# A change to a kernel

A Trainium2 kernel in Tile. Each change is traced through the code before it is run; then its result is given, and at the end why.

## The reference

~~~python
import numpy as np
import jax
import jax.numpy as jnp
def _softmax(x, axis=-1):
    return jax.nn.softmax(x, axis=axis)
def _gelu(x):
    return jax.nn.gelu(x, approximate=True)
def _silu(x):
    return jax.nn.silu(x)
def _sigmoid(x):
    return jax.nn.sigmoid(x)
def _layernorm(x, axis=-1, eps=1e-05):
    m = jnp.mean(x, axis=axis, keepdims=True)
    v = jnp.var(x, axis=axis, keepdims=True)
    return (x - m) / jnp.sqrt(v + eps)
def _scatter_add(tgt, idx, src, axis=0):
    return tgt.at[idx].add(src)
def _segment_sum(src, seg, n):
    return jax.ops.segment_sum(src, seg, n)
kernel_name = 'mk_sandwich_d1_jaxref_r4_343e3b'
def setup_inputs(seed: int=0):
    np.random.seed(seed)
    _w = jnp.asarray
    def _L0_attn_setup():
        import jax, jax.numpy as jnp
        import numpy as np
        H = 16
        G = 4
        THETA = 10000.0
        def _rope(x, cos, sin):
            x0 = x[..., ::2]
            x1 = x[..., 1::2]
            r0 = x0 * cos - x1 * sin
            r1 = x0 * sin + x1 * cos
            return jnp.stack([r0, r1], axis=-1).reshape(x.shape)
        key = jax.random.key(seed)
        ks = jax.random.split(key, 5)
        B, S, D = (2, 512, 256)
        return {'x': jax.random.normal(ks[0], (B, S, D), jnp.float32), 'Wq': jax.random.normal(ks[1], (D, D), jnp.float32) * 0.02, 'Wk': jax.random.normal(ks[2], (D, D // G), jnp.float32) * 0.02, 'Wv': jax.random.normal(ks[3], (D, D // G), jnp.float32) * 0.02, 'Wo': jax.random.normal(ks[4], (D, D), jnp.float32) * 0.02}
    _L0_attn_in = _L0_attn_setup()
    def _L0_ffn_setup():
        import jax, jax.numpy as jnp
        import numpy as np
        THRESH_FACTOR = 0.7
        def ternary_quantize(w):
            delta = THRESH_FACTOR * jnp.mean(jnp.abs(w))
            return jnp.where(w > delta, 1.0, jnp.where(w < -delta, -1.0, 0.0)).astype(w.dtype)
        key = jax.random.key(seed)
        k1, k2, k3 = jax.random.split(key, 3)
        B, S, D_IN, D_OUT = (8, 1024, 256, 256)
        inp = {'input': jax.random.normal(k1, (B, S, D_IN), dtype=jnp.float32), 'weight': jax.random.normal(k2, (D_OUT, D_IN), dtype=jnp.float32) * (1.0 / np.sqrt(D_IN)), 'alpha': jnp.ones((1,), dtype=jnp.float32), 'bias': jax.random.normal(k3, (D_OUT,), dtype=jnp.float32) * (1.0 / np.sqrt(D_IN))}
        return inp
    _L0_ffn_in = _L0_ffn_setup()
    _d = {'L0_attn_x': _L0_attn_in['x'], 'L0_attn_Wq': _L0_attn_in['Wq'], 'L0_attn_Wk': _L0_attn_in['Wk'], 'L0_attn_Wv': _L0_attn_in['Wv'], 'L0_attn_Wo': _L0_attn_in['Wo'], 'L0_ffn_weight': _L0_ffn_in['weight'], 'L0_ffn_alpha': _L0_ffn_in['alpha'], 'L0_ffn_bias': _L0_ffn_in['bias']}
    _x0 = _d['L0_attn_x']
    _d['L0_attn_x'] = jax.random.normal(jax.random.fold_in(jax.random.key(seed), 1), (8, 1024, 256), dtype=_x0.dtype)
    del _x0
    return _d
def reference(L0_attn_x, L0_attn_Wq, L0_attn_Wk, L0_attn_Wv, L0_attn_Wo, L0_ffn_weight, L0_ffn_alpha, L0_ffn_bias):
    def _L0_attn_ref(x, Wq, Wk, Wv, Wo):
        import jax, jax.numpy as jnp
        import numpy as np
        H = 16
        G = 4
        THETA = 10000.0
        def _rope(x, cos, sin):
            x0 = x[..., ::2]
            x1 = x[..., 1::2]
            r0 = x0 * cos - x1 * sin
            r1 = x0 * sin + x1 * cos
            return jnp.stack([r0, r1], axis=-1).reshape(x.shape)
        B, S, D = x.shape
        hd = D // H
        Hkv = H // G
        q = x @ Wq
        k = x @ Wk
        v = x @ Wv
        k = jnp.repeat(k.reshape(B, S, Hkv, hd), G, axis=2)
        v = jnp.repeat(v.reshape(B, S, Hkv, hd), G, axis=2)
        inv = 1.0 / THETA ** (jnp.arange(0, D, 2, dtype=jnp.float32) / D)
        ang = jnp.arange(S, dtype=jnp.float32)[:, None] * inv[None, :]
        q = _rope(q, jnp.cos(ang)[None], jnp.sin(ang)[None])
        angk = ang[:, :hd // 2]
        k = _rope(k, jnp.cos(angk)[None, :, None, :], jnp.sin(angk)[None, :, None, :])
        q = q.reshape(B, S, H, hd).transpose(0, 2, 1, 3)
        k = k.transpose(0, 2, 1, 3)
        v = v.transpose(0, 2, 1, 3)
        scores = jnp.einsum('bhqd,bhkd->bhqk', q, k) / jnp.sqrt(jnp.float32(D))
        p = jax.nn.softmax(scores, axis=-1)
        o = jnp.einsum('bhqk,bhkd->bhqd', p, v)
        o = o.transpose(0, 2, 1, 3).reshape(B, S, D)
        return o @ Wo
    def _L0_ffn_ref(input, weight, alpha, bias):
        import jax, jax.numpy as jnp
        import numpy as np
        THRESH_FACTOR = 0.7
        def ternary_quantize(w):
            delta = THRESH_FACTOR * jnp.mean(jnp.abs(w))
            return jnp.where(w > delta, 1.0, jnp.where(w < -delta, -1.0, 0.0)).astype(w.dtype)
        w_ternary = ternary_quantize(weight)
        w_eff = w_ternary * alpha
        out = jnp.einsum('bsd,od->bso', input, w_eff) + bias
        return out
    x = L0_attn_x
    x = x + _layernorm(_L0_attn_ref(_layernorm(x, axis=-1), L0_attn_Wq, L0_attn_Wk, L0_attn_Wv, L0_attn_Wo), axis=-1)
    x = x + _layernorm(_L0_ffn_ref(_layernorm(x, axis=-1), L0_ffn_weight, L0_ffn_alpha, L0_ffn_bias), axis=-1)
    return x
_drawn_inputs = setup_inputs
def setup_inputs(seed=0):
    import zlib
    import numpy as np
    out = dict(_drawn_inputs(seed))
    spreads = {}
    factors = {'L0_attn_Wq': 3.738, 'L0_attn_Wk': 3.697, 'L0_ffn_bias': 8.0}
    for name, (base, spread) in spreads.items():
        noise = np.random.default_rng([zlib.crc32(name.encode()), seed]).standard_normal(out[name].shape)
        drawn = base * np.exp(spread * noise) if base else spread * noise
        out[name] = jnp.asarray(drawn.astype(out[name].dtype))
    for name, factor in factors.items():
        out[name] = (out[name] * factor).astype(out[name].dtype)
    return out
~~~

## The kernel

This version passes the check below. Parts that the changes do not touch are left out, as marked.

~~~python
from contextlib import ExitStack
import concourse.bass as bass
import concourse.tile as tile
from concourse import mybir
from concourse.masks import make_identity
from concourse._compat import with_exitstack
F32 = mybir.dt.float32
F32R = mybir.dt.float32r
AF = mybir.ActivationFunctionType
ALU = mybir.AluOpType
AX = mybir.AxisListType
PSUM = bass.MemoryType.PSUM
DRAM = bass.MemoryType.DRAM
P = 128
H = 16
HKV = 4
G = H // HKV
HD = 16
UT = 4
UQ = UT * P
# ... lines 21 to 23 left out
def kernel_body(
    ctx: ExitStack,
# ... lines 26 to 40 left out
    out: bass.AP,
):
    nc = tc.nc
    B, S, D = x.shape
    DK = HKV * HD
    ROT = D + DK
    QKV = ROT + DK
    ND = D // P
    NK = S // P
    UPB = S // UQ
    NU = B * UPB
    NROW = 3 * HD
    SPU = G * NK
    NSTEP = NU * SPU
    LEAD, START = 13, 10
    const = ctx.enter_context(tc.tile_pool(name="const", bufs=1))
    xp = ctx.enter_context(tc.tile_pool(name="xp", bufs=2))
# ... lines 58 to 69 stand in the diff
        t = xp.tile([P, UT, D], F32, tag=tag, name=f"{tag}_{u}", bufs=bufs)
        src = x[b, half * UQ : (half + 1) * UQ, :].rearrange("(t p) d -> p t d", p=P)
        for ts in (slice(0, 2), slice(2, 4)) if u == 0 else (slice(0, 4),):
            nc.sync.dma_start(out=t[:, ts, :], in_=src[:, ts, :])
        return t
    x_sb = {0: load_x(0, "x", 2)}
    ident = const.tile([P, P], F32, name="ident")
    make_identity(nc, ident)
    mhalf = const.tile([P, 2], F32, name="mhalf")
    nc.gpsimd.memset(mhalf, -0.5)
    fill = const.tile([32, 2, P], F32, name="fill")
    for i, value in enumerate((0.0, -1.0)):
        nc.gpsimd.memset(fill[:, i, :], value)
    ident_r = const.tile([P, P], F32R, name="ident_r")
    nc.scalar.copy(ident_r, ident)
    wqkv = tailp.tile([P, ND, QKV], F32, tag="hl0", name="wqkv")
    for src, lo, n in ((w_q, 0, D), (w_k, D, DK), (w_v, ROT, DK)):
        nc.sync.dma_start(
            out=wqkv[:, :, lo : lo + n], in_=src.rearrange("(c p) n -> p c n", p=P)
        )
    cos_q_sb, sin_q_sb = (const.tile([P, S], F32, name=f"{n}_q_sb") for n in ("cos", "sin"))
    cos_k_sb = const.tile([P, NK, DK // 2], F32, name="cos_k_sb")
    sin_k_sb = const.tile([P, NK, DK], F32, name="sin_k_sb")
    nc.sync.dma_start(out=cos_k_sb, in_=cos_k)
    nc.sync.dma_start(out=sin_k_sb, in_=sin_k)
    fill_d = dram.tile([2, 32 * P], F32, tag="fill", name="fill_d", bufs=1)
    for half in range(UPB):
        tok = slice(half * UQ, (half + 1) * UQ)
        nc.sync.dma_start(out=cos_q_sb[:, tok], in_=cos_q[:, tok])
        nc.sync.dma_start(out=sin_q_sb[:, tok], in_=sin_q[:, tok])
        if half == 0:
# ... lines 101 to 105 left out
    bias_bc = const.tile([P, D], F32, name="bias_bc")
# ... lines 107 to 110 left out
    for i in range(2):
        q_st.append(const.tile([P, G, 2, UQ], F32R, name=f"q_st{i}"))
    for i in range(3):
        k_st.append(const.tile([P, 2, S], F32R, name=f"k_st{i}"))
        v_aug.append(const.tile([P, NK, HKV, 32], F32, name=f"v_aug{i}"))
    def fill_rows(st, value, lo, n):
        flat = "p c t -> p (c t)" if len(st.shape) == 3 else "p j c t -> p (j c t)"
        for a in range(2):
            dst = st[64 * a + lo : 64 * a + lo + n].bitcast(F32).rearrange(flat)
# ... lines 120 to 127 left out
    def split_hi(eng, hi, src):
        if eng is nc.gpsimd:
            eng.tensor_scalar(hi, src, 1.0, 0.0, ALU.mult, ALU.add)
        else:
            nc.scalar.copy(hi, src)
    def split_lo(eng, lo, src, hi):
        eng.tensor_tensor(lo, src, hi.bitcast(F32), ALU.subtract)
    def split(eng, hi, lo, src, hi_eng=None):
        split_hi(hi_eng or eng, hi, src)
        split_lo(eng, lo, src, hi)
    def parts_of(w, name):
        return [const.tile(list(w.shape), F32R, name=name + l) for l in "hl"]
    def by_pairs(w):
        return w[:, :, :D].rearrange("p c (m e) -> p c e m", e=2)
    def by_place(w):
        return w[:, :, :D].rearrange("p c (e m) -> p c e m", e=2)
    spare = [1]
# ... lines 145 to 151 stand in the diff
    ffn = {}
    def measure():
        ffn["ones"] = work.tile([P, P], F32, tag="qt", name="ones", bufs=1)
        nc.gpsimd.memset(ffn["ones"], 1.0)
        ffn["w"] = tailp.tile([P, ND, D], F32, tag="a0", name="fw")
        nc.sync.dma_start(out=ffn["w"], in_=ffn_w.rearrange("(c p) d -> p c d", p=P))
    def add_up():
        part = ffn["part"] = small.tile([P, 1], F32, tag="part", name="part")
        nc.vector.tensor_reduce(part, ffn["w"], AX.XY, ALU.add, apply_absolute_value=True)
    def threshold():
        tot = psum([P, 1], "tot")
        nc.tensor.matmul(tot, ffn["ones"], ffn["part"], start=True, stop=True)
        delta = ffn["delta"] = small.tile([P, 2], F32, tag="delta", name="delta")
        for i, sign in enumerate((1.0, -1.0)):
            nc.scalar.mul(delta[:, i : i + 1], tot, sign / (D * D))
    def ternarize():
        fw, delta = ffn["w"], ffn["delta"]
        nc.gpsimd.tensor_scalar(delta, delta, THRESH_FACTOR, 0.0, ALU.mult, ALU.add)
        up = ffn["up"] = tailp.tile([P, ND, D], F32, tag="a1", name="up")
        down = tailp.tile([P, ND, D], F32, tag="x10", name="down")
# ... lines 172 to 174 left out
    def transpose_ternary():
        pt = psum([P, ND, D], "pt_w")
# ... lines 177 to 182 left out
    def ln_stats(src):
        n = src.shape[1]
        mv = small.tile([P, 2, 2], F32, tag="mv", name="mv")[:, :n]
        st = small.tile([P, 2, 6], F32, tag="bnst", name="bnst")
# ... lines 187 to 190 left out
        sc = small.tile([P, 2, 2], F32, tag="lnsc", name="lnsc")[:, :, :n]
        nc.gpsimd.tensor_scalar(sc[:, 1, :], mv[:, :, 1], EPS, 1.0, ALU.add, ALU.mult)
        nc.gpsimd.tensor_tensor(sc[:, 1, :], sc[:, 1, :], mhalf[:, :n], ALU.pow)
        nc.gpsimd.tensor_scalar(sc[:, 0, :], mv[:, :, 0], -1.0, 0.0, ALU.mult, ALU.add)
        return mv, sc
    def ln_apply(eng, dst, src, stats):
        mv, sc = stats
        for t in range(src.shape[1]):
            if eng is nc.scalar:
                eng.activation(dst[:, t, :], src[:, t, :], AF.Identity, bias=sc[:, 0, t : t + 1])
                eng.mul(dst[:, t, :], dst[:, t, :], sc[:, 1, t : t + 1])
                continue
            eng.tensor_scalar(
                dst[:, t, :],
                src[:, t, :],
                sc[:, 0, t : t + 1] if eng is nc.gpsimd else mv[:, t, 0:1],
                sc[:, 1, t : t + 1],
                ALU.add if eng is nc.gpsimd else ALU.subtract,
                ALU.mult,
            )
    def transposed(src, tag, name, copy=nc.scalar.copy):
# ... lines 212 to 217 left out
        dst = work.tile([P, ND, 2 * P], F32R, tag=tag, name=name, bufs=2 if tag[0] == "x" else 1)
# ... lines 219 to 221 left out
    def chunk(part, c):
        return part[c] if isinstance(part, list) else part[:, c]
    def product(out, left, right, terms=TERMS):
        steps = [(i, j, c) for i, j in terms for c in range(ND)]
        for k, (i, j, c) in enumerate(steps):
            nc.tensor.matmul(
                out,
                chunk(left[i], c),
# ... lines 230 to 233 left out
    def columns(parts, lo, n=P):
        return [part[:, :, lo : lo + n] for part in parts]
# ... lines 236 to 241 left out
    class Project:
        def __init__(self, u, eng):
            self.u, self.eng = u, eng
            self.b, self.half = divmod(u, UPB)
            self.xt, self.sc, self.hl = {}, {}, {}
            self.q_rot = None
            if u not in (1, 2):
                xn = qkp.tile([P, UT, D], F32, tag="xn", name=f"xn_{u}", bufs=2)
                xs = qkp.tile([P, 2, UT, D], F32R, tag="hl", name=f"xs_{u}")
                self.xn = [xn[:, 2 * p : 2 * p + 2, :] for p in range(2)]
                self.xs = [[xs[:, l, 2 * p : 2 * p + 2, :] for l in range(2)] for p in range(2)]
            else:
                self.xn = [
                    tailp.tile([P, 2, D], F32, tag=f"xn{p}", name=f"xn_{u}_{p}") for p in range(2)
                ]
                self.xs = [
                    [ep.tile([P, 2, D], F32R, tag="e", name=f"xs_{u}_{p}_{l}") for l in range(2)]
                    for p in range(2)
                ]
        def stats(self, p):
            self.sc[p] = ln_stats(x_sb[self.u][:, 2 * p : 2 * p + 2, :])
        def norm(self, p, eng=None):
            src = x_sb[self.u][:, 2 * p : 2 * p + 2, :]
            ln_apply(eng or self.eng, self.xn[p], src, self.sc[p])
        def hi(self, p, eng=None):
            split_hi(eng or self.eng, self.xs[p][0], self.xn[p])
        def lo(self, p, eng=None):
            split_lo(eng or self.eng, self.xs[p][1], self.xn[p], self.xs[p][0])
        def begin(self, p):
# ... lines 271 to 273 left out
            self.lo(p)
        def x(self, p, l):
            self.xt[p, l] = transposed(self.xs[p][l], f"xt{l}", f"xt{l}_{self.u}_{p}")
        def kv(self, p):
            if p == 0:
                self.pkv = psum([P, UQ], f"pkv_{self.u}")
            xt = [self.xt[p, l] for l in range(2)]
            product(self.pkv[:, self.tokens(p)], columns(wqkv_s, D, 2 * DK), xt)
            if p == 1:
                self.kv_t = qkp.tile([P, UQ], F32, tag="kv_t", name=f"kv_t_{self.u}")
                nc.scalar.copy(self.kv_t, self.pkv)
        def v(self):
            lo = 0 if self.u < 2 else DK
            pt = psum([P, UT, P], f"ptv_{self.u}")
            for t in range(UT):
                src = self.kv_t[lo:, t * P : (t + 1) * P]
                nc.tensor.transpose(pt[:, t, lo:], src, ident[lo:, lo:])
            if lo == 0:
                self.k_rot = qkp.tile([P, UT, DK], F32, tag="k_rot", name=f"k_rot_{self.u}")
# ... lines 293 to 295 left out
            nc.scalar.copy(
                v_aug[self.b % 3][:, self.half * UT : (self.half + 1) * UT, :, 0:HD],
                pt[:, :, DK:].rearrange("p t (r d) -> p t r d", d=HD),
            )
        def rotate_k(self):
            eng, ts = self.eng, slice(self.half * UT, (self.half + 1) * UT)
            rot = self.k_rot
            t2 = work.tile([P, UT, DK], F32, tag="t2k", name=f"t2k_{self.u}", bufs=1)
# ... lines 304 to 308 left out
            cos = cos_k_sb[:, ts].unsqueeze(3).to_broadcast([P, UT, DK // 2, 2])
            eng.tensor_tensor(pairs, pairs, cos, ALU.mult)
            eng.tensor_tensor(rot, rot, t2, ALU.add)
        def split_k(self):
            self.k_parts = qkp.tile([P, UT, 2, DK], F32R, tag="k_parts", name=f"ks_{self.u}")
            hi, lo = (self.k_parts[:, :, l] for l in range(2))
            split(self.eng, hi, lo, self.k_rot, nc.scalar)
        def k(self):
            pt = psum([P, UQ], f"ptk_{self.u}", F32R)
            for t in range(UT):
# ... lines 319 to 323 left out
            self.hl["k"] = ep.tile([P, UQ], F32R, tag="e", name=f"hlk_{self.u}")
            nc.scalar.copy(self.hl["k"], pt.bitcast(F32))
        def kv_and_dram(self):
# ... lines 327 to 329 left out
            d_k = dram.tile([DK, UQ], F32, tag="d_k", name=f"d_k_{u}")
# ... lines 331 to 335 left out
        def kt(self):
            rotate(
                self.eng, self.k_rot, cos_kt_sb[:, self.half], sin_kt_sb[:, self.half],
                work.tile([P, 2, P], F32, tag="t2k", name=f"t2k_{self.u}", bufs=1),
# ... lines 340 to 342 left out
            dk = self.dk = dram.tile([2, DK, UQ], F32, tag="dk", name=f"dk_{self.u}")
# ... lines 344 to 348 left out
        def q_product(self, p):
            if self.q_rot is None:
                self.q_rot = qkp.tile([P, 2, UQ], F32, tag="xn", name=f"q_rot_{self.u}", bufs=2)
            pq = psum([P, 2, 2 * P], f"pq_{self.u}_{p}")
# ... lines 353 to 357 left out
        def rotate_q(self, p, eng=None):
            eng = eng or self.eng
            ts = slice(self.half * UQ + 2 * p * P, self.half * UQ + 2 * (p + 1) * P)
            rot = self.q_rot[:, :, self.tokens(p)]
            t2 = work.tile([P, 2, 2 * P], F32, tag="t2", name=f"t2_{self.u}_{p}", bufs=1)
            rotate(eng, rot, cos_q_sb[:, ts], sin_q_sb[:, ts], t2)
        def split_q(self, p, parts=(0, 1), eng=None, hi_eng=None):
            if "q" not in self.hl:
                self.hl["q"] = qkp.tile([P, 2, 2, UQ], F32R, tag="hl", name=f"hlq_{self.u}")
            eng, src = eng or self.eng, self.q_rot[:, :, self.tokens(p)]
            hi, lo = (self.hl["q"][:, l, :, self.tokens(p)] for l in range(2))
            if 0 in parts:
                split_hi(hi_eng or eng, hi, src)
            if 1 in parts:
                split_lo(eng, lo, src, hi)
# ... lines 373 to 376 left out
        def q_to_dram(self):
            dq[self.u] = dram.tile([2, D, UQ], F32, tag="dq", name=f"dq_{self.u}")
# ... lines 379 to 383 left out
        def stack_keys(self):
            keys = slice(self.half * UQ, (self.half + 1) * UQ)
# ... lines 386 to 392 left out
    def row_pickers():
        sel = q_st[1].rearrange("p j c t -> p (j c t)")[:, : 4 * G * P]
        nc.vector.memset(sel.bitcast(F32), 0.0)
        sel = sel.rearrange("p (l e j x) -> p l e j x", l=2, e=2, j=G)
        selk = tailp.tile([P, 2, P], F32R, tag="hl1", name="selk")
        nc.vector.memset(selk.bitcast(F32), 0.0)
        half = small.tile([P, P // 2], F32, tag="half", name="half", bufs=1)
        nc.vector.tensor_tensor(half, ident[:, : P // 2], ident[:, P // 2 :], ALU.add)
        eye = half.rearrange("p (a j d) -> p j a d", a=2, j=G)
# ... lines 402 to 411 left out
        nc.vector.tensor_reduce(shift, rows, AX.XY, ALU.add)
        nc.vector.tensor_scalar(shift, shift, -1.0, None, ALU.mult)
        low = const.tile([8 * UT, 1], F32, name="low")
        rows = ident[: 8 * UT, : 8 * UT].rearrange("p (a l x) -> p a l x", a=2, l=2)[:, :, 1]
        nc.vector.tensor_reduce(low, rows, AX.XY, ALU.add)
        nc.vector.tensor_scalar(low, low, -1.0, None, ALU.mult)
        return sel, selk, shift, low
    class PickRows:
        def __init__(self, sels):
            self.sel, self.selk, self.shift = sels[:3]
        def k(self, u, r):
            ps = psum([P, UQ], f"pk_{u}_{r}")
            nc.tensor.matmul(ps, self.selk[:, r], projects[u].hl["k"], start=True, stop=True)
            nc.scalar.activation(
                k_st[0][:, r, u * UQ : (u + 1) * UQ], ps, AF.Identity, bias=self.shift
            )
        def q(self, j, c, p=None):
            tok = slice(0, UQ) if p is None else slice(2 * p * P, 2 * (p + 1) * P)
            ps = psum([P, UQ], f"pqs_{j}_{c}")[:, tok]
# ... lines 431 to 439 left out
            copy = nc.vector.tensor_copy if j == p == 0 else nc.scalar.copy
            copy(q_st[0][:, j, c, tok], ps)
    def stack_queries(u):
        for a in range(2):
            for band, l in enumerate((0, 1, 0)):
                row = 64 * a + HD * band
                nc.sync.dma_start(
                    out=q_st[u % 2][row : row + HD].bitcast(F32),
                    in_=dq[u][l].rearrange("(a j c d) t -> a d j c t", c=ND, a=2, j=G)[a],
                )
        fill_rows(q_st[u % 2], 0, NROW, 64 - NROW if u == 1 else 2)
    mx = {}
    def block_queries(i, r2=slice(None)):
        u, j = divmod(i, G)
        if u < NU - 1:
            return q_st[u % 2][:, j, r2, :]
# ... lines 456 to 508 stand in the diff
        nc.vector.tensor_reduce(m, halves, AX.X, ALU.max)
    def shift_rows(i):
        m = mhl.pop(i)
        pm = psum([8 * UT, P], f"pm_{i}")
        nc.tensor.transpose(pm, m.rearrange("p a l x -> p (a l x)"), ident)
        mh = work.tile([8 * UT, P], F32R, tag="mh", name=f"mh_{i}")
        nc.scalar.copy(mh, pm)
        mhl[i] = pm, mh
    def shift_low(i):
        pm, mh = mhl.pop(i)
        ml = work.tile([8 * UT, P], F32R, tag="ml", name=f"ml_{i}")
        nc.vector.scalar_tensor_tensor(ml, mh.bitcast(F32), sels[3], pm, ALU.mult, ALU.add)
        n = 4 * UT
        for a in range(2):
            row = 64 * a + NROW
            dst = block_queries(i)[row : row + 2].bitcast(F32)
            if len(dst.shape) == 4:
                dst = dst.rearrange("l j c t -> l (j c) t")
            shifts[i] = nc.sync.dma_start(out=dst, in_=ml[n * a : n * a + n, :].bitcast(F32)).ins
    es, av_ps, av_sb, d_av = {}, {}, {}, {}
    def exp_scores(n, r2, a, sc):
        i, kt = divmod(n, NK)
        queries = block_queries(i, r2)
        rows = slice(64 * a, 64 * a + 64)
        nc.tensor.matmul(
            sc if len(queries.shape) == 2 else sc.rearrange("p (j t) -> p j t", j=G),
            k_st[(i // G // UPB) % 3][rows, r2, kt * P : (kt + 1) * P],
            queries[rows],
# ... lines 537 to 558 stand in the diff
            av_ps[0] = ps_av.tile([P, UQ], F32, tag="av", name=f"av_{i}")
        for kt in range(first // UQ, (end - 1) // UQ + 1):
            lo, hi = max(first - kt * UQ, 0), min(end - kt * UQ, UQ)
            for r in (1, 2, 3, 0):
                nc.tensor.matmul(
                    av_ps[0][32 * r : 32 * r + 32, lo:hi],
                    va[:, kt, r, :],
                    es[i * NK + kt, r // 2, r % 2][:, lo:hi],
                    start=(kt == 0 and lo == 0),
                    stop=(kt == NK - 1 and hi == UQ),
                )
    def av_out(i):
        u, j = divmod(i, G)
        a = av_sb[u, j] = avp.tile([P, UQ], F32, tag="avsb", name=f"avsb_{i}")
        if i < NU * G - 1:
            nc.scalar.copy(a, av_ps[0])
        else:
            half = UQ // 2
            nc.scalar.copy(a[:, :half], av_ps[0][:, :half])
            nc.vector.tensor_copy(a[:, half:], av_ps[0][:, half:])
        if u < NU - 1:
            if j == 0:
                d_av[u] = dram.tile([H, 32, UQ], F32, tag="d_av", name=f"d_av_{u}")
            nc.sync.dma_start(out=d_av[u][HKV * j : HKV * (j + 1)], in_=a)
    class Tail:
        width = 2
        def __init__(self, u):
            self.u = u
            self.xr = load_x(u, "xr", 1)
            self.a, self.on, self.hl, self.xt, self.x1, self.sc = {}, {}, {}, {}, {}, {}
        def new(self, what, p):
            shape, dtype = ([P, 2, 2, D], F32R) if what == "hl" else ([P, 2, D], F32)
            return tailp.tile(shape, dtype, tag=f"{what}{p}", name=f"{what}_{self.u}_{p}")
        def eng(self, p):
            return nc.gpsimd
        def copy(self, p):
            return nc.scalar.copy
# ... lines 596 to 601 stand in the diff
                    out=self.on[c].rearrange("p t d -> p (t d)"),
                    in_=d_av[self.u][8 * c : 8 * c + 8, 0:HD, :],
                )
            self.den = small.tile([P, UQ // 8], F32, tag="den", name=f"den_{self.u}", bufs=1)
            nc.sync.dma_start(
                out=self.den, in_=d_av[self.u][:, HD, :].rearrange("i (g t) -> i g t", g=8)
            )
        def invert(self):
            nc.vector.reciprocal(self.den, self.den)
            d_rec = dram.tile([2, 2 * HKV, UQ], F32, tag="d_rec", name=f"d_rec_{self.u}")
            nc.sync.dma_start(
                out=d_rec.rearrange("c i (g t) -> (c i g) t", g=8), in_=self.den
            )
            for c in range(2):
                self.a[c] = self.new("a", c)
                nc.sync.dma_start(
                    out=self.a[c].rearrange("p t d -> p (t d)"),
                    in_=d_rec[c].unsqueeze(1).to_broadcast([2 * HKV, HD, UQ]),
                )
        def scale(self, c):
# ... lines 622 to 629 left out
        def split(self, p):
            hl = self.hl[p] = self.new("hl", p)
            if self.eng(p) is nc.gpsimd:
# ... lines 633 to 636 left out
        def x(self, p, l):
            self.xt[p, l] = transposed(self.hl[p][:, l], f"ot{l}", f"ot{l}_{self.u}_{p}")
        def attn(self, p):
            pa = psum([P, self.width, D], f"pa_{self.u}_{p}")
# ... lines 641 to 644 left out
        def add(self, p):
            x1 = self.x1[p] = self.new("x1", p)
            ln_apply(self.eng(p), x1, self.a[p], self.sc[p])
            self.eng(p).tensor_tensor(x1, x1, self.xr[:, self.tiles(p), :], ALU.add)
        def norm(self, p):
            self.on[p] = self.new("xn", p)
            ln_apply(self.eng(p), self.on[p], self.x1[p], self.sc[p])
        def stats_a(self, p):
            self.sc[p] = ln_stats(self.a[p])
            self.add(p)
        def stats_x(self, p):
            self.sc[p] = ln_stats(self.x1[p])
            self.norm(p)
            self.split(p)
        def stats_f(self, p):
            self.sc[p] = ln_stats(self.a[p])
            self.end(p)
        def ffn(self, p):
            eng = self.eng(p)
            pf = psum([P, self.width, D], f"pf_{self.u}_{p}")
# ... lines 665 to 668 left out
            bias = bias_bc.unsqueeze(1).to_broadcast([P, self.width, D])
            if eng is nc.gpsimd:
                nc.scalar.activation(f, pf, AF.Identity, scale=alpha_bc)
# ... lines 672 to 674 left out
        def end(self, p):
            u, f = self.u, self.a[p]
            ln_apply(self.eng(p), f, f, self.sc[p])
            self.eng(p).tensor_tensor(f, self.x1[p], f, ALU.add)
            b, half = divmod(u, UPB)
            tiles = out[b, half * UQ : (half + 1) * UQ, :].rearrange("(t p) d -> p t d", p=P)
            nc.sync.dma_start(out=tiles[:, self.tiles(p), :], in_=f)
    class LastTail(Tail):
        width = 1
        def __init__(self, u):
            super().__init__(u)
            self.xn = qkp.tile([P, UT, D], F32, tag="xn", name="xn_last", bufs=2)
        def new(self, what, p):
# ... lines 688 to 690 left out
            if what == "hl":
                tile = k_st[i][:, p // 2, (p % 2) * 2 * D : (p % 2 + 1) * 2 * D]
# ... lines 693 to 700 left out
        def n(self, t):
            pt = psum([P, G, HKV, 32], f"po_{self.u}_{t}")
            for j in range(G):
                nc.tensor.transpose(
                    pt[:, j].rearrange("p r d -> p (r d)"),
                    av_sb[self.u, t][:, j * P : (j + 1) * P],
                    ident,
                )
            if self.eng(t) is nc.gpsimd:
                po = work.tile([P, G, HKV, 32], F32, tag="qt", name=f"pos_{self.u}_{t}", bufs=1)
                nc.scalar.copy(po, pt)
                pt = po
            rec = small.tile([P, G, HKV], F32, tag="rec", name=f"rec_{self.u}_{t}")
            nc.vector.reciprocal(rec, pt[:, :, :, HD])
            self.on[t] = self.new("xn", t)
            nc.vector.tensor_tensor(
                self.on[t][:, 0, :].rearrange("p (j r d) -> p j r d", r=HKV, d=HD),
                pt[:, :, :, 0:HD],
                rec.unsqueeze(3).to_broadcast([P, G, HKV, HD]),
# ... lines 720 to 722 left out
        def o(self, p):
            xt = transposed(self.hl[p][:, :, 0, :], "ot0", f"ot_{self.u}_{p}", self.copy(p))
# ... lines 725 to 727 left out
        def sa(self, p):
            self.sc[p] = ln_stats(self.a[p])
        sf = sa
        def sx(self, p):
            self.sc[p] = ln_stats(self.x1[p])
        def warm(self, n):
            for _ in range(n):
                nc.tensor.matmul(self.junk, ident_r, k_st[1][:, 0, :UQ], start=True, stop=True)
    todo = {}
    def at(step, f, *args):
        assert step >= -START
        todo.setdefault(step, []).append((f, args))
# ... lines 740 to 742 left out
    def begin_tail(u):
        tails[u] = Tail(u) if u < NU - 1 else LastTail(u)
    def part(of, u, name, *args):
        getattr(of[u], name)(*args)
    wo_s = []
    def prepare_wo():
        wo = tailp.tile([P, ND, D], F32, tag="xn1", name="wo")
        rows = w_o.rearrange("(r c h d) n -> h r d c n", r=HKV, c=2, h=2)
        for i in range(2 * HKV):
            nc.sync.dma_start(out=wo[HD * i : HD * (i + 1)], in_=rows[i // HKV, i % HKV])
        wo_s.extend(parts_of(wo, "wo"))
        split(nc.gpsimd, *wo_s, wo)
    def load(u):
        x_sb[u] = load_x(u, "x", 2)
    P_PARTS = (
        (26, "begin", 0), (33, "x", 0, 0), (34, "x", 0, 1), (37, "begin", 1), (43, "x", 1, 0),
        (45, "x", 1, 1), (49, "kv_and_dram"), (51, "q", 0), (52, "kt"), (53, "v"), (55, "q", 1),
        (57, "q_to_dram"),
    )
    L_PARTS = (
        (10, "n", 0), (13, "o", 0), (15, "attn", 0), (16, "stats_a", 0), (19, "stats_x", 0),
        (21, "n", 1), (22, "x", 0), (23, "o", 1), (23, "ffn", 0), (24, "attn", 1),
        (25, "stats_a", 1), (25, "stats_f", 0), (26, "n", 2), (27, "stats_x", 1), (28, "o", 2),
# ... lines 766 to 778 stand in the diff
            nc.tensor.matmul(warm[0], ident_r, sels[0][:, 0, 0], start=True, stop=True)
    x_parts = [("x", p, l) for p in range(2) for l in range(2)]
    def pick(name, *args):
        getattr(picks[0], name)(*args)
    def second(name, *args):
        return lambda: getattr(projects[1], name)(*args)
    def third(name, *args):
        return lambda: getattr(projects[2], name)(*args)
    def behind_shift(i, f, *args):
        with tc.issue_after(shifts[i]):
            f(*args)
    for k, fs in enumerate((
        [second("x", 1, 0), second("x", 1, 1), second("kv", 0)],
        [second("kv", 1), (pick, "q", 0, 0, 1), (pick, "q", 0, 1, 1), second("v"),
         second("rotate_k"), second("split_k")],
        [(pick, "q", 1, 0), (keep_warm, 1)],
        [(keep_warm, 3), second("k"), (keep_warm, 4), (pick, "k", 1, 0), (pick, "k", 1, 1),
# ... lines 796 to 798 left out
        [second("q_product", 1), third("stats", 1), third("hi", 0, nc.scalar), third("lo", 0),
         (pick, "q", 2, 0)],
        [(pick, "q", 2, 1), third("norm", 1, nc.scalar), third("hi", 1, nc.scalar),
         third("lo", 1), (keep_warm, 3), (fill_constant_parts, 1)],
# ... lines 803 to 812 left out
        [(behind_shift, 1, third("kt"))],
# ... lines 814 to 818 left out
    for u in range(3, NU):
        start = SPU * (u - 4)
        steps = P_FIRST if u == 3 else [k for k, *_ in P_PARTS]
# ... lines 822 to 829 left out
        for k, (_, *p) in zip(steps, P_PARTS):
            at(start + k, part, projects, u, *p)
    for u in range(2, NU):
        at(SPU * (u - 1) + 1, stack_queries, u)
    for u in range(NU - 1):
        start = SPU * (u + 1)
        at(start + 1, begin_tail, u)
        steps = [k for k, *_ in T_PARTS] if u < NU - 2 else T_LAST
        for k, (_, *p) in zip(steps, T_PARTS):
            at(start + k, part, tails, u, *p)
    at(SPU * (NU - 1) + 8, begin_tail, NU - 1)
    for k, *p in L_PARTS:
        at(SPU * (NU - 1) + k, part, tails, NU - 1, *p)
    def maxima_by(s):
        return s + 4 * START + 2 * sum(s >= k for k in (28, 36, 52, 68, 84, 100))
    def banked(f, args):
        return f in (shift_rows, threshold, transpose_ternary) or (
# ... lines 847 to 871 stand in the diff
                if banks == 0:
                    break
                banks -= 1
            ready.pop(0)
            f(*args)
            if f is shift_rows:
                split_later.append(args[0])
    def take_low():
        while split_later:
# ... lines 881 to 925 stand in the diff
        sels = row_pickers()
        warm.append(ps_av.tile([P, UQ], F32, tag="av", name="warm"))
        keep_warm(11)
        p0 = projects[0] = Project(0, nc.vector)
        p1 = projects[1] = Project(1, nc.gpsimd)
        for p in range(2):
            p0.stats(p)
        wqkv_s = parts_of(wqkv, "wqkv")
        nc.scalar.copy(by_place(wqkv_s[0]), by_pairs(wqkv))
        nc.scalar.copy(wqkv_s[0][:, :, D:], wqkv[:, :, D:])
        for p in range(2):
            p0.norm(p)
            p0.hi(p)
        for p in range(2):
            p0.lo(p)
        split_lo(nc.gpsimd, wqkv_s[1][:, :, D:], wqkv[:, :, D:], wqkv_s[0][:, :, D:])
# ... lines 942 to 947 left out
        for p in x_parts:
            part(projects, 0, *p)
# ... lines 950 to 956 left out
        p1.lo(0)
# ... lines 958 to 963 left out
        p0.rotate_q(1, nc.gpsimd)
        p0.k()
        spare[0] = 0
        picks.append(PickRows(sels))
        picks[0].q(0, 0, 0)
        p1.lo(1, nc.vector)
        picks[0].k(0, 0)
        picks[0].q(0, 1, 0)
        picks[0].k(0, 1)
        p1.x(0, 0)
        p1.x(0, 1)
        p0.split_q(1, eng=nc.gpsimd, hi_eng=nc.scalar)
        for n in range(-START, 0):
            start_step(n)
        s = 0
        while s < 8:
            s = window(s)
# ... lines 981 to 989 stand in the diff
        last.junk = ps_av.tile([P, UQ], F32, tag="av", name="junk")
        for name, p in (
            ("stats_x", 2), ("n", 3), ("warm", 5), ("o", 3), ("warm", 4), ("attn", 3), ("x", 2),
            ("warm", 4), ("sa", 3), ("ffn", 2), ("warm", 8), ("add", 3), ("sx", 3), ("sf", 2),
            ("norm", 3), ("split", 3), ("warm", 8), ("x", 3), ("end", 2), ("warm", 4), ("ffn", 3),
            ("stats_f", 3),
        ):
            getattr(last, name)(p)
def _tables(S, D, DK):
    import numpy as np
    inv = np.float32(1.0) / np.float32(10000.0) ** (
        np.arange(0, D, 2, dtype=np.float32) / np.float32(D)
    )
    ang = np.arange(S, dtype=np.float32)[:, None] * inv[None, :]
    c, s = np.cos(ang), np.sin(ang)
    ck, sk = (np.concatenate([t[:, : HD // 2]] * (DK // HD), axis=1) for t in (c, s))
    of_kt = [
        t.reshape(-1, UT, P, DK // 2).transpose(1, 3, 0, 2).reshape(P, -1, P) for t in (ck, sk)
# ... lines 1008 to 1022 left out
def kernel(**inputs):
# ... lines 1024 to 1033 left out
    for name, a in given.items():
        arrays[f"in_{name}"] = a
        args.append(
            nc.dram_tensor(
# ... lines 1038 to 1040 left out
    args.append(nc.dram_tensor("out_x", shape, F32, kind="ExternalOutput").ap())
# ... lines 1042 to 1045 left out
~~~

## The check

Each version is built for the chip and then run in the instruction-level simulator with its race detector on. The run must end, and the outputs must be finite and agree with the reference within bounds. A version can fail by a data race, a semaphore race, a deadlock, NaN or inf, wrong values, a read of memory that it has not written, or a refusal by the build. The simulator fills memory that was never written with NaN and refuses most reads of bytes that still belong to an earlier tile. Tile gives a tile its slot at its first write; tiles of one tag take their slots in the order in which the code first writes them, while other ready work may be reordered; a deadlock over slots is found when the kernel is built.

## Change 1, to the kernel above

~~~diff
--- before.py
+++ after.py
@@ -58,12 +58,12 @@
     small = ctx.enter_context(tc.tile_pool(name="small", bufs=4))
     work = ctx.enter_context(tc.tile_pool(name="work", bufs=2))
     qkp = ctx.enter_context(tc.tile_pool(name="qkp", bufs=1))
-    ep = ctx.enter_context(tc.tile_pool(name="ep", bufs=12))
+    ep = ctx.enter_context(tc.tile_pool(name="ep", bufs=13))
     avp = ctx.enter_context(tc.tile_pool(name="avp", bufs=5))
     tailp = ctx.enter_context(tc.tile_pool(name="tailp", bufs=1))
     dram = ctx.enter_context(tc.tile_pool(name="dram", bufs=3, space=DRAM))
-    ps_mx = ctx.enter_context(tc.tile_pool(name="ps_mx", bufs=2, space=PSUM))
-    ps_e = ctx.enter_context(tc.tile_pool(name="ps_e", bufs=3, space=PSUM))
+    ps_mx = ctx.enter_context(tc.tile_pool(name="ps_mx", bufs=3, space=PSUM))
+    ps_e = ctx.enter_context(tc.tile_pool(name="ps_e", bufs=4, space=PSUM))
     ps_av = ctx.enter_context(tc.tile_pool(name="ps_av", bufs=1, space=PSUM))
     def load_x(u, tag, bufs):
         b, half = divmod(u, UPB)
@@ -145,7 +145,7 @@
     def psum(shape, name, dtype=F32):
         if spare[0]:
             spare[0] += 1
-            if spare[0] % 5 < 2:
+            if spare[0] % 7 < 3:
                 return ps_mx.tile(shape, dtype, tag="sm", name=name)
         return ps_e.tile(shape, dtype, tag="se", name=name)
     wt = const.tile([P, ND, D], F32R, name="wt")
@@ -456,53 +456,40 @@
         return q_st[u % 2][:, :, r2, j * P : (j + 1) * P]
     def head_and_tile(i, r2, t):
         return r2 * UT + t if i // G < NU - 1 else 2 * t + r2
-    def max_scores(v):
-        i, k = divmod(v // 2, 2 * NK)
-        u, part = i // G, v % 2
-        if i == 0:
-            a, ch, t, r2 = 1 - part, k // NK, k // 2 % UT, k % 2
-        else:
-            a, ch, t, r2 = 1 - k % 2, part, k // 4, k // 2 % 2
+    unmeasured, taken, mhl, shifts = [[], []], [0], {}, {}
+    def max_half(a):
+        if taken[0] % (4 * NK) == 0:
+            i = taken[0] // (4 * NK)
+            mx[i] = small.tile([P, 2, 2 * UT, 2], F32, tag="mx", name=f"mx_{i}")
+            late = range(2) if i == 0 else (None,)
+            order = [
+                (i, t, r2, ch if first is None else first)
+                for first in late for t in range(UT) for r2 in range(2)
+                for ch in (range(2) if first is None else (first,))
+            ]
+            for queue in unmeasured:
+                queue.extend(order)
+        return a if unmeasured[a] else 1 - a
+    def max_scores(a):
+        i, t, r2, ch = unmeasured[a].pop(0)
+        u = i // G
         queries = block_queries(i, r2)
         queries = queries[:, t * P : (t + 1) * P] if u < NU - 1 else queries[:, t]
-        if part == 0:
-            sm[0] = ps_mx.tile([P, 2, 512], F32, tag="sm", name=f"sm_{i}_{k}")
-            if k == 0:
-                mx[i] = small.tile([P, 2, 2 * UT, 2], F32, tag="mx", name=f"mx_{i}")
-            reduced.clear()
         rows = slice(64 * a, 64 * a + 64)
-        scores = nc.tensor.matmul(
-            sm[0][:, part, :],
+        sm = ps_mx.tile([P, 512], F32, tag="sm", name=f"sm_{i}_{a}_{t}_{r2}_{ch}")
+        nc.tensor.matmul(
+            sm,
             queries[rows],
             k_st[(u // UPB) % 3][rows, r2, ch * 512 : (ch + 1) * 512],
             start=True,
             stop=True,
         )
-        if part == 0:
-            return
-        if reduced:
-            tc.declare_no_dep(scores.ins, early[0], reason="another bank")
-        if i == 0:
-            nc.vector.tensor_reduce(
-                mx[i][:, ::-1, head_and_tile(i, r2, t), ch], sm[0], AX.X, ALU.max
-            )
-        else:
-            reduce_halves(i, k, 2)
-        if k == 2 * NK - 1:
+        x = head_and_tile(i, r2, t)
+        nc.vector.tensor_reduce(mx[i][:, a, x, ch : ch + 1], sm, AX.X, ALU.max)
+        taken[0] += 1
+        if taken[0] % (4 * NK) == 0:
             shift_join(i)
-            due.append((v // 4 + (1 if i < 3 else 2), i))
-    def reduce_halves(i, k, n):
-        lo = len(reduced)
-        a, t, r2 = 1 - k % 2, k // 4, k // 2 % 2
-        early[0] = nc.vector.tensor_reduce(
-            mx[i][:, a, head_and_tile(i, r2, t), lo:n], sm[0][:, lo:n, :], AX.X, ALU.max
-        ).ins
-        reduced.extend(range(lo, n))
-    def reduce_early(v):
-        i, k = divmod(v // 2, 2 * NK)
-        if i > 0 and v % 2:
-            reduce_halves(i, k, 1)
-    sm, mhl, shifts, reduced, early = {}, {}, {}, [], [None]
+            due.append((taken[0] + (4 if i < 3 else 6), i))
     def shift_join(i):
         m = mhl[i] = small.tile([P, 2, 2, 2 * UT], F32, tag="mc", name=f"mc_{i}")
         halves = mx.pop(i).unsqueeze(2).to_broadcast([P, 2, 2, 2 * UT, 2])
@@ -537,22 +524,17 @@
             start=True,
             stop=True,
         )
-    def exp_one(s):
-        n, (a, r2) = s // 4, divmod(s % 4, 2)
+    def exp_half(s):
+        return s % 2
+    def exp_one(s, late=False):
+        n, (r2, a) = s // 4, divmod(s % 4, 2)
         assert n // NK in shifts
         i, kt = divmod(n, NK)
         e = es[n, r2, a] = ep.tile([P, UQ], F32, tag="e", name=f"e_{i}_{kt}_{r2}_{a}")
-        sc = ps_e.tile([P, 512], F32, tag="se", name=f"se_{i}_{kt}_{r2}_{a}")
+        pool, tag = (ps_mx, "sm") if late and a else (ps_e, "se")
+        sc = pool.tile([P, 512], F32, tag=tag, name=f"se_{i}_{kt}_{r2}_{a}")
         exp_scores(n, r2, a, sc)
         nc.scalar.activation(e, sc, AF.Exp, scale=1.0 / D**0.5)
-    def exp_two(n, r2):
-        i, kt = divmod(n, NK)
-        sc = ps_mx.tile([P, 2, 512], F32, tag="sm", name=f"se_{i}_{kt}_{r2}")
-        for a in range(2):
-            exp_scores(n, r2, a, sc[:, a, :])
-        for a in range(2):
-            e = es[n, r2, a] = ep.tile([P, UQ], F32, tag="e", name=f"e_{i}_{kt}_{r2}_{a}")
-            nc.scalar.activation(e, sc[:, a, :], AF.Exp, scale=1.0 / D**0.5)
     def av_piece(i, first, end):
         va = v_aug[(i // G // UPB) % 3]
         if first == 0:
@@ -596,6 +578,7 @@
         def tiles(self, p):
             return slice(self.width * p, self.width * (p + 1))
         def fetch(self):
+            assert (self.u, G - 1) in av_sb
             for c in range(2):
                 self.on[c] = self.new("xn", c)
                 nc.sync.dma_start(
@@ -766,13 +749,13 @@
         (29, "attn", 2), (29, "x", 1), (30, "stats_a", 2), (30, "ffn", 1), (31, "stats_f", 1),
     )
     T_PARTS = (
-        (1, "fetch"), (7, "invert"), (8, "scale", 0), (9, "scale", 1), (12, "attn", 0),
+        (2, "fetch"), (7, "invert"), (8, "scale", 0), (9, "scale", 1), (12, "attn", 0),
         (15, "attn", 1), (15, "stats_a", 0), (17, "stats_a", 1), (19, "stats_x", 0),
         (23, "stats_x", 1), (24, "x", 0, 0), (25, "x", 0, 1), (26, "ffn", 0), (27, "x", 1, 0),
         (29, "x", 1, 1), (31, "ffn", 1), (31, "stats_f", 0), (33, "stats_f", 1),
     )
     P_FIRST = (47, 51, 52, 54, 57, 58, 59, 60, 62, 61, 63, 64)
-    T_LAST = (1, 3, 4, 5, 9, 10, 11, 14, 17, 20, 21, 21, 22, 24, 25, 26, 23, 27)
+    T_LAST = (2, 3, 4, 5, 9, 10, 11, 14, 17, 20, 21, 21, 22, 24, 25, 26, 23, 27)
     warm = []
     def keep_warm(n):
         for _ in range(n):
@@ -847,25 +830,31 @@
             f is part and args[2] in ("x", "q", "v", "kv_and_dram", "attn", "ffn", "n", "o")
         )
     REGULAR = 40
-    ends = 4 * (NSTEP - LEAD)
+    LESS, MORE = 2, 10
+    LAG = 6
     ready = []
+    def at_hand():
+        return bool(due) and (due[0][0] <= taken[0] or taken[0] == 4 * NSTEP)
+    def waits_for_bank():
+        return any(banked(*p) for p in ready) or at_hand()
     def window_size(s):
         left = 4 * NK - s % (4 * NK)
-        if s >= ends:
-            return 4
-        if s == 6:
-            return 2
-        size = min(2 if s >= REGULAR and any(banked(*p) for p in ready) else 3, left, ends - s)
-        if left - size == 1:
-            size += 1 if size == 2 else -1
-        return size
-    maxima = [0]
+        if taken[0] == 4 * NSTEP:
+            return 4 - s % 4
+        size = 3 if s >= REGULAR and waits_for_bank() else 4
+        return left if left < 4 else 3 if left in (5, 6) else size
+    def maxima_of(s, size):
+        time = maxima_by(s + size)
+        n = time - taken[0]
+        if s >= REGULAR:
+            less = LESS if s >= 4 * 4 * NK else 0
+            n = max(time - less, min(time + MORE, taken[0] + (4 if size < 4 else 3))) - taken[0]
+        return max(0, min(n, 4 * NSTEP - taken[0]))
     def collect(n):
-        if due and due[0][0] <= maxima_by(4 * n + 4) // 4 - 1:
-            i = due.pop(0)[1]
-            ready.insert(0, (shift_rows, (i,)))
         ready.extend(todo.pop(n, ()))
     def do_parts(banks):
+        if at_hand():
+            ready.insert(0, (shift_rows, (due.pop(0)[1],)))
         while ready:
             f, args = ready[0]
             if banked(f, args):
@@ -881,45 +870,44 @@
             shift_low(split_later.pop(0))
     def start_step(n):
         for q in range(4):
-            max_scores(maxima[0])
-            maxima[0] += 1
+            max_scores(max_half((q + 1) % 2))
             if q == 1:
                 take_low()
         collect(n)
         do_parts(99)
-    behind, done, split_later = [], [], []
-    def av_windows(lag):
-        while len(behind) > lag:
-            i, s, size = behind.pop(0)
-            first = s % (4 * NK)
-            av_piece(i, first * P, (first + size) * P)
-            if first + size == 4 * NK:
+    done, split_later, av_at = [], [], [0]
+    def av_until(end):
+        i, first = divmod(av_at[0], 4 * NK)
+        last = end - i * 4 * NK
+        last = 4 * NK if last >= 4 * NK - 2 else last
+        if last > first:
+            av_piece(i, first * P, last * P)
+            av_at[0] += last - first
+            if last == 4 * NK:
                 done.append(i)
     def window(s):
-        late, size = s >= ends, window_size(s)
+        late, size = taken[0] == 4 * NSTEP, window_size(s)
         if done:
             av_out(done.pop())
-        if late:
-            for r2 in range(2):
-                exp_two(s // 4, r2)
-        else:
-            end = min(maxima_by(s + size), 4 * NSTEP)
-            for q in range(max(size, end - maxima[0])):
-                if q < size:
-                    exp_one(s + q)
-                if maxima[0] < end:
-                    max_scores(maxima[0])
-                    maxima[0] += 1
-                if q == 0:
-                    take_low()
-            reduce_early(maxima[0])
+        n, half, end = maxima_of(s, size), None, s + size
+        first = s
+        while s < end or n > 0:
+            for _ in range(min(2, end - s)):
+                exp_one(s, late)
+                half = exp_half(s)
+                s += 1
+            if s - first <= 2:
+                take_low()
+            for _ in range(n if s == end else min(2, n)):
+                half = max_half(1 - half)
+                max_scores(half)
+                n -= 1
         take_low()
-        behind.append((s // (4 * NK), s, size))
-        for n in range(s // 4, (s + size) // 4):
-            collect(n)
-        do_parts(3 - size if REGULAR <= s < ends else 99)
-        av_windows(1 if late else 2)
-        return s + size
+        for step in range(first // 4, s // 4):
+            collect(step)
+        do_parts(4 - size if REGULAR <= first and not late else 99)
+        av_until(s - (4 if late else LAG))
+        return s
     E = mybir.EngineType
     due, picks = [], []
     with tc.manual_schedule(engines={E.PE, E.DVE, E.Activation, E.Pool}):
@@ -981,9 +969,9 @@
     with tc.manual_schedule(engines={E.PE, E.DVE, E.Activation}):
         while s < 4 * NSTEP:
             s = window(s)
-        av_windows(0)
-        av_out(NU * G - 1)
-        assert not (todo or due or ready or split_later)
+        av_until(s)
+        av_out(done.pop())
+        assert av_at[0] == s and not (todo or due or ready or split_later or done)
     spare[0] = 1
     with tc.manual_schedule(engines={E.PE, E.DVE, E.Activation, E.Pool}):
         last = tails[NU - 1]
~~~

### Trace

1. The hunks, in order.
- Pools: `ep` 12→13 slots of 2 KiB, `ps_mx` 2→3, `ps_e` 3→4.
- `psum()`: the split between `sm` and `se` is 3 in 7.
- Maxima: queues per row half `a`, one [P,512] `sm` tile and one reduce per maximum. `reduce_early` and `declare_no_dep` go.
- `exp_one`: order (r2, a). Late, a=1 uses `sm`. `exp_two` goes.
- `fetch`: step 2, with an assert.
- Windows: sizes up to 4, `maxima_of`, `at_hand`, `av_until` with LAG 6.
- End: new drain and asserts.

2. PSUM. Before, two slots of [P,2,512] F32 took 4 banks, plus 3 and 1. Now every printed `sm` tile is at most 512 fp32: [P,512], [P,ND,D]=2·256, [P,G,HKV,32]=512. The sum is 3+4+1=8 banks, all of them.

3. SBUF, bytes per partition, from printed shapes.
- `const`: q_st 32768, k_st 24576, v_aug 12288, q tables 8192, k tables 3072, kt tables 2048, wqkv parts 6144, wo parts 4096, wt 2048, the rest about 3100; 98336.
- `xp` 12288, `work` 19456, `qkp` 21504, `ep` 26624, `avp` 10240, `tailp` 20480, `small` about 2400.
- Total about 211300. The Trainium skill gives 224 KiB less 16 KiB of scratch, about 208 KiB. It fits by less than 2 KB, though left-out lines may hold small tiles. This margin stays the uncertain one.

4. Do the queues cover each maximum once? For i=0, `late` is range(2): 2·4·2=16 entries. For others 4·2·2=16. Two queues give 32=4·NK, and a refill happens only at `taken[0] % 32 == 0`, when both are empty. `max_half` falls back to the other queue, so no pop is from an empty list. Each reduce writes `mx[i][:, a, x, ch : ch + 1]`, [P,1] from [P,512]; all 32 places are written before `shift_join`.

5. Are the operands there at the start? Step -10 takes a=1,0,1,0, so t=0, r2=0,1 in each half, as before. Tile t=2 comes in step -8, after `pick q 0 * 1` at -9. ch=1 begins at maximum 16, step -6, after `pick k 1 *` at -7. Block 1 starts at maximum 32, step -2, as before.

6. Are shifts present before `assert n // NK in shifts`? Block 0: taken reaches 32 in step -3, due at 36, `shift_rows` in step -2, `take_low` in step -1. Block 1: taken is 64 at s=24 and 70≥68 at s=28; rows then, low in window 28..32, before step 7 is collected. That matches the old time for `behind_shift`. Block 2: due at 100, time(54)=100, so rows by about 60. In the steady part taken is at least s+50; block i is due at 32i+38, met by s=32i-12, or 32i-9 with overshoot. If that window had size 4, `banks` is 0 and the entry stays first; the next has size 3 (32i-6) and issues it; the next runs `take_low`. That is before 32i.

7. Can maxima run ahead of their data? The lead is at most time+10, taken ≤ s+62. Unit u's queries are stacked at s=128(u-1)+8, its maxima start no earlier than 128u-62. From unit 4 on, projection of u ends at step 32u-71 (unit 3's, by `P_FIRST`, at step 32), against maxima from about 32u-16. The lines that place `stack_keys` and unit 1's queries are left out; the printed parts leave many steps. Parts now issue one bank per 3 exps: about 20 banked parts a unit need 60 of 128 slots.

8. Slots of tag `e`. A window at s starts with AV at s-6 at worst, except at a block end. Tiles from 4·floor((s-6)/4) to s+3 live: with s-6≡3 mod 4 that is 4+6+3=13. Exactly 13 slots. At a block end, a jump from 29 to an end of 33 clips to 32, leaving s=39: tiles 32..42, 11. Early, window 8..12 holds tiles 0..11, twelve, leaving one for `xs_2`; before, window 8..11 held eleven of twelve, also leaving one. So the demand on those reads is unchanged.

9. Does AV read unwritten `es`? A piece to s-6 needs step (s-7)//4 whole: 4·that+4 ≤ s-3. The extension to 32 needs local end ≥30, so s local ≥36, or 34 late. All four tiles exist. The first piece is now columns 0..256 with `start`; the next kt=0 piece, start off, finds cleared bits and overwrites, by the PSUM rule of the skill; kt=1 onwards adds.

10. `ps_av`: `done` is popped at the next window's start, before another `av_until`, so `av_out` precedes the next `av` tile. The `warm` tile: the first `av_piece` comes at the end of the window reaching 8, after steps 0 and 1, as before.

11. `fetch`: unit u's last block completes when its local s is at least 36, at most about +6 into the next unit; `av_out` opens the next window. Step start+2 is collected at s≥+12. The assert holds.

12. `pm` holds a `se` slot until `shift_low`; `take_low` comes after two exps, with four slots. Its inputs are issued on PE and ACT before it. Row halves 0 and 64 writing at once land in different live tiles, hence different banks; reuse of a bank waits for its reader.

13. End: when taken is 2048, at s near 1990, late windows are 4-s%4, and `at_hand` releases shift 63 before 2016. The last `av_until(s-4)` reaches local 28; `av_until(s)` reaches 32 and `done` gets 63. The asserts hold. `due` is a closure name bound before the first call.

14. Weighing: no printed line yields a failure. The riskiest new access is the write of the thirteenth live `e` tile, closed by `bufs=13` with `LAG = 6`. The remaining doubt is SBUF space and left-out users of removed names. The forecast is a pass.

Verdict before the run: it passes the check (chance of passing: 80 in 100).

### Result

The version passed the check.

## Why change 1 passed

A near version produced NaN or inf:

~~~text
NonfiniteError: d_av_12_19823 has 2048 nan elements, 25%
~~~

From that version to this one:

~~~diff
--- before.py
+++ after.py
@@ -579,4 +579,5 @@
             return slice(self.width * p, self.width * (p + 1))
         def fetch(self):
+            assert (self.u, G - 1) in av_sb
             for c in range(2):
                 self.on[c] = self.new("xn", c)
@@ -749,5 +750,5 @@
     )
     T_PARTS = (
-        (1, "fetch"), (7, "invert"), (8, "scale", 0), (9, "scale", 1), (12, "attn", 0),
+        (2, "fetch"), (7, "invert"), (8, "scale", 0), (9, "scale", 1), (12, "attn", 0),
         (15, "attn", 1), (15, "stats_a", 0), (17, "stats_a", 1), (19, "stats_x", 0),
         (23, "stats_x", 1), (24, "x", 0, 0), (25, "x", 0, 1), (26, "ffn", 0), (27, "x", 1, 0),
@@ -755,5 +756,5 @@
     )
     P_FIRST = (47, 51, 52, 54, 57, 58, 59, 60, 62, 61, 63, 64)
-    T_LAST = (1, 3, 4, 5, 9, 10, 11, 14, 17, 20, 21, 21, 22, 24, 25, 26, 23, 27)
+    T_LAST = (2, 3, 4, 5, 9, 10, 11, 14, 17, 20, 21, 21, 22, 24, 25, 26, 23, 27)
     warm = []
     def keep_warm(n):
@@ -878,5 +879,6 @@
     def av_until(end):
         i, first = divmod(av_at[0], 4 * NK)
-        last = min(end - i * 4 * NK, 4 * NK)
+        last = end - i * 4 * NK
+        last = 4 * NK if last >= 4 * NK - 2 else last
         if last > first:
             av_piece(i, first * P, last * P)
~~~

The delicate place is `fetch`. It reads `d_av[u]`, whose last quarter is written only by `av_out` of the unit's block j=3. `do_parts` runs before `av_until` in a window, and `av_out` opens the next one.

The near version needed `end` to reach the full 32, so s had to be 6 past the boundary. With window ends at +4 and +8, the first gives end 30 and leaves the block open. The second collects step 1 and issues `fetch`, and only then finishes the block. The `d_av` write therefore comes later in the code than the read.

The message fits the `den` read `d_av[self.u][:, HD, :]`: 16·512=8192 elements, with HKV=4 missing heads giving 2048, 25% (likely; the message names only a `d_av` tensor).

Here `last >= 4 * NK - 2` closes the block at +4, +6 or +7, so `av_out` opens the window after that. `(2, "fetch")` is collected only at +12 or later, and `assert (self.u, G - 1) in av_sb` checks the order while building. By count, either the rounding or the later step would suffice alone; neither was run alone.

The deciding rule, a write issued before its read in code order, comes from the code and the message.

On a chip. No chip run of this version is shown, and a pass in the simulator leaves that open.

The trace in hindsight. The forecast was right. Step 11 decided it: `av_out` opens a window before step 2 is collected at +12, so the assert holds. One figure there is off: "at most about +6 into the next unit"; windows of 3 then 4 finish the block at +7, still followed by a window start before +12. Step 14 ranked the thirteenth `e` slot as the riskiest access, while the near run shows the `fetch` order was the fragile one. The result settles the fit in SBUF left open in step 3 and the doubt about left-out users of removed names. Step 7 rested partly on left-out lines for `stack_keys` and unit 1, and step 8 on an estimate for `xs_2`.

To carry over. When the lag or window size of a software pipeline changes, recount for every window pattern which window issues the last producer and which issues a consumer placed by a fixed step number, including the order of the calls inside one window.
